# A change to a kernel

A Trainium2 kernel in Tile. Each change is traced through the code before it is run; then its result is given, and at the end why.

## The inputs

From the reference program:

~~~python
kernel_name = 'mk_decoder_postln_d4_seqx_r4_3a42c5'
~~~

The reference program's inputs, by name, type and shape:

~~~text
x: float32 [2, 1024, 256]
ctx_768: float32 [2, 154, 192]
mask_BxS2_bk0: bool [2, 154]
L0_attn_keys: float32 [4, 512, 256]
L0_attn_values: float32 [4, 512, 256]
L0_attn_attn_mask: bool [4, 512]
L0_attn_mu_r: float32 [256]
L0_attn_mu_k: float32 [256]
L0_attn_mu_v: float32 [256]
L0_attn_mu_g: float32 [256]
L0_attn_mu_a: float32 [256]
L0_attn_mu_d: float32 [256]
L0_attn_dA: float32 [256, 64]
L0_attn_dB: float32 [64, 256]
L0_attn_db: float32 [256]
L0_attn_aA: float32 [256, 64]
L0_attn_aB: float32 [64, 256]
L0_attn_ab: float32 [256]
L0_attn_gA: float32 [256, 64]
L0_attn_gB: float32 [64, 256]
L0_attn_rW1: float32 [256, 307]
L0_attn_rb1: float32 [307]
L0_attn_rW2: float32 [307, 256]
L0_attn_rb2: float32 [256]
L0_attn_kW1: float32 [256, 307]
L0_attn_kb1: float32 [307]
L0_attn_kW2: float32 [307, 256]
L0_attn_kb2: float32 [256]
L0_attn_vW1: float32 [256, 307]
L0_attn_vb1: float32 [307]
L0_attn_vW2: float32 [307, 256]
L0_attn_vb2: float32 [256]
L0_attn_oW1: float32 [256, 307]
L0_attn_ob1: float32 [307]
L0_attn_oW2: float32 [307, 256]
L0_attn_ob2: float32 [256]
L0_attn_rem_mult: float32 [256]
L0_attn_iclr_mix: float32 [256]
L0_attn_bonus_mult: float32 [256]
L0_attn_ln_g: float32 [256]
L0_attn_ln_b: float32 [256]
L0_xattn_wq: float32 [256, 256]
L0_xattn_bq: float32 [256]
L0_xattn_wk: float32 [192, 256]
L0_xattn_bk: float32 [256]
L0_xattn_wv: float32 [192, 256]
L0_xattn_bv: float32 [256]
L0_xattn_wo: float32 [256, 256]
L0_xattn_bo: float32 [256]
L0_ffn_rms_weight: float32 [256]
L0_ffn_gate_w: float32 [8, 256]
L0_ffn_w1: float32 [8, 896, 256]
L0_ffn_w2: float32 [8, 256, 896]
L0_ffn_w3: float32 [8, 896, 256]
L1_attn_Wq: float32 [256, 256]
L1_attn_Wkv: float32 [256, 512]
L1_attn_q_g: float32 [16]
L1_attn_q_b: float32 [16]
L1_attn_k_g: float32 [16]
L1_attn_k_b: float32 [16]
L1_attn_Wwin: float32 [256, 32]
L1_attn_bwin: float32 [32]
L1_attn_Wout: float32 [256, 256]
L1_xattn_Wq: float32 [256, 256]
L1_xattn_bq: float32 [256]
L1_xattn_Wk: float32 [192, 256]
L1_xattn_bk: float32 [256]
L1_xattn_Wv: float32 [192, 256]
L1_xattn_bv: float32 [256]
L1_xattn_Wo: float32 [256, 256]
L1_xattn_bo: float32 [256]
L1_ffn_w1: float32 [1024, 256]
L1_ffn_b1: float32 [1024]
L1_ffn_w2: float32 [256, 1024]
L1_ffn_b2: float32 [256]
L2_attn_q_w: float32 [256, 256]
L2_attn_kv_w: float32 [32, 256]
L2_attn_proj_w: float32 [256, 256]
L2_attn_proj_b: float32 [256]
L2_xattn_Wq: float32 [256, 256]
L2_xattn_bq: float32 [256]
L2_xattn_Wk: float32 [192, 256]
L2_xattn_bk: float32 [256]
L2_xattn_Wv: float32 [192, 256]
L2_xattn_bv: float32 [256]
L2_ffn_rW1: float32 [256, 1024]
L2_ffn_rb1: float32 [1024]
L2_ffn_rW2: float32 [1024, 1024]
L2_ffn_rb2: float32 [1024]
L2_ffn_rW3: float32 [1024, 8]
L2_ffn_rb3: float32 [8]
L2_ffn_eW1: float32 [8, 256, 1024]
L2_ffn_eb1: float32 [8, 1024]
L2_ffn_eW2: float32 [8, 1024, 256]
L2_ffn_eb2: float32 [8, 256]
L3_attn_Wq: float32 [256, 256]
L3_attn_Wkv: float32 [128, 256]
L3_attn_Wproj: float32 [256, 256]
L3_xattn_ln_x_g: float32 [192]
L3_xattn_ln_x_b: float32 [192]
L3_xattn_ln_l_g: float32 [256]
L3_xattn_ln_l_b: float32 [256]
L3_xattn_qn_g: float32 [64]
L3_xattn_kn_g: float32 [64]
L3_xattn_Wq: float32 [256, 256]
L3_xattn_Wkv: float32 [512, 192]
L3_xattn_Wlkv: float32 [512, 256]
L3_xattn_Wo: float32 [256, 256]
L3_xattn_bo: float32 [256]
L3_ffn_W1: float32 [1024, 256]
L3_ffn_b1: float32 [1024]
L3_ffn_W2: float32 [256, 1024]
L3_ffn_b2: float32 [256]
~~~

## The kernel

This version passes the check below. Parts that the changes do not touch are left out, as marked.

~~~python
from contextlib import ExitStack
import numpy as np
import concourse.bass as bass
import concourse.tile as tile
from concourse import mybir
from concourse._compat import with_exitstack
F = mybir.dt.float32
BF = mybir.dt.bfloat16
U8 = mybir.dt.uint8
I32 = mybir.dt.int32
AF = mybir.ActivationFunctionType
ALU = mybir.AluOpType
AX = mybir.AxisListType
B, S, D = 2, 1024, 256
T = B * S
NT = T // 128
TPB = S // 128
SK, DC = 154, 192
KH = SK // 2
H, HD = 16, 16
NCH = -(-H * SK // 128)
E0 = 307
NE = 8
CAP = 160
CH = CAP // 2
# ... lines 26 to 57 left out
ROWS, NROW = _offsets(_rows(), lambda n: n)
# ... lines 59 to 62 left out
def _constants():
# ... lines 64 to 74 left out
    parts = {
# ... lines 76 to 137 left out
class Decoder:
    def __init__(self, ctx, tc, ins, out):
        self.tc, self.nc, self.ins, self.out = tc, tc.nc, ins, out
# ... lines 141 to 160 left out
        self.ident = self.k("ident")
        self.ones_row = self.k("ones")[0:1, :]
        self.flip = 0
    def k(self, name):
        w = dict(_CONST)[name]
        return self.cst[:, CST[name]:CST[name] + w]
# ... lines 167 to 169 left out
    def pa(self):
        return self.psa.tile([128, 512], F, name="pa")
    def pt(self):
        return self.pst.tile([128, 512], F, name="pt")
    def po(self):
        return self.pso.tile([128, 512], F, name="po")
    def copy(self, dst, src):
        self.flip ^= 1
        if self.flip:
            self.nc.scalar.copy(dst, src)
        else:
            self.nc.vector.tensor_copy(dst, src)
    def mm(self, out, pairs):
        n = len(pairs)
        for i, (l, r) in enumerate(pairs):
            self.nc.tensor.matmul(out, l, r, start=(i == 0), stop=(i == n - 1))
    def row_pair(self, row, m=128):
        return (self.ones_row[:, :m], row)
# ... lines 188 to 215 left out
        ps = self.pt()
# ... lines 217 to 235 left out
    def residual(self, i, ps):
        self.nc.vector.tensor_tensor(self.x[:, i], self.x[:, i], ps, ALU.add)
        self.stats(i)
    def stats(self, i):
        self.nc.vector.bn_stats(self.st[:, i], self.x[:, i])
        self.nc.vector.bn_aggr(self.mv[:, i], self.st[:, i])
# ... lines 242 to 279 left out
    def l0_attn(self, w, after_loads):
        nc, tc = self.nc, self.tc
        self.make_xT()
        with ExitStack() as cx:
            dram = cx.enter_context(tc.tile_pool(name="l0dram", bufs=1, space=bass.MemoryType.DRAM))
            scr = {}
            with tc.tile_pool(name="l0a", bufs=2) as p:
# ... lines 287 to 358 left out
        nc.scalar.activation(by_chunk(dec), cum, AF.Exp, scale=LD)
        nc.scalar.activation(by_chunk(inv), cum, AF.Exp, scale=-LD)
        nc.scalar.activation(sg, sg, AF.Exp, scale=LD)
# ... lines 362 to 385 left out
    def l0_scan(self, w, scr, cx):
# ... lines 387 to 395 left out
        for s in range(TPB):
# ... lines 397 to 411 left out
            for j in range(4):
                u, a = divmod(j, 2)
                A, AB = slice(64 * a, 64 * a + C), slice(64 * a, 64 * a + 64)
                for g in chains:
                    b, c = g
                    X = S4[g][:, j]
# ... lines 418 to 430 left out
                    add = p.tile([128, 128], F, name="add", bufs=4)
# ... lines 432 to 456 left out
        xm = p.tile([128, 2, B, 128], F, name="xg", bufs=1)
# ... lines 458 to 475 left out
        gate = p.tile([128, 2, B, 128], F, name="xg", bufs=1)
# ... lines 477 to 499 left out
    def masked_heads(self, dst, src, n):
        sh = [128, 8, n]
        self.nc.gpsimd.tensor_tensor(dst, src.unsqueeze(1).to_broadcast(sh),
                                     self.k("hmask").unsqueeze(2).to_broadcast(sh), ALU.mult)
    def xattn(self, w, after_loads, layer, clip):
# ... lines 505 to 507 left out
        with ExitStack() as cx:
            dram = cx.enter_context(tc.tile_pool(name="xadram", bufs=1, space=bass.MemoryType.DRAM))
            p1 = cx.enter_context(tc.tile_pool(name="xa1", bufs=1))
# ... lines 511 to 519 left out
            for i in range(NT):
# ... lines 521 to 538 left out
                flat = e.rearrange("p h k -> p (h k)")
# ... lines 540 to 569 left out
        ps = self.po()
        self.mm(ps[:, :D], [(oT[:, c], wo[:, c]) for c in range(2)] + ([self.row_pair(bo)] if bo is not None else []))
        self.residual(i, ps[:, :D])
    def top2(self, p, lg):
        nc = self.nc
        sh = [128, NT, NE]
        bc = lambda a: a.unsqueeze(2).to_broadcast(sh)
        desc = self.k("desc").unsqueeze(1).to_broadcast(sh)
# ... lines 578 to 598 left out
        m1, h1, m2, h2 = res
        return m1, m2, h1, h2
    def weigh(self, p, m1, m2, h1, h2):
        nc = self.nc
        sh = [128, NT, NE]
        cw = p.tile(sh, F, name="cw")
        t = p.tile(sh, F, name="t2t")
        nc.vector.tensor_tensor(cw, h1, m1.unsqueeze(2).to_broadcast(sh), ALU.mult)
        nc.vector.tensor_tensor(t, h2, m2.unsqueeze(2).to_broadcast(sh), ALU.mult)
        nc.vector.tensor_tensor(cw, cw, t, ALU.add)
        return cw
# ... lines 610 to 612 left out
    IF = 896
    def load_l0_ffn(self):
        s = self.slot()
        return {"gate": self.load(s, self.ins["L0f_gate"])}
    def l0_ffn(self, w, after_loads):
        nc, tc = self.nc, self.tc
        NB, NC = self.NB, self.IF // 128
        with ExitStack() as cx:
            dram = cx.enter_context(tc.tile_pool(name="f0dram", bufs=1, space=bass.MemoryType.DRAM))
            p1 = cx.enter_context(tc.tile_pool(name="f01", bufs=1))
            p = cx.enter_context(tc.tile_pool(name="f0", bufs=3))
            hd = dram.tile([T, D], F, name="hd")
            yd = dram.tile([2 * T + 128, D], F, name="yd")
# ... lines 626 to 630 left out
            for i in range(NT):
# ... lines 632 to 637 left out
                pl = self.po()
                self.mm(pl[:, :NE], [(self.xt(c, i), w["gate"][:, c]) for c in range(2)])
                self.copy(lg[:, i], pl[:, :NE])
                nc.gpsimd.tensor_tensor(self.x[:, i], self.x[:, i], self.x[:, i], ALU.add)
            m1, m2, h1, h2 = self.top2(p1, lg)
            with tc.tile_pool(name="f0b", bufs=1) as pb:
                widx, gidx, sidx = self.l0_blocks(pb, h1, h2)
                idx = p1.tile([128, 3, NB], I32, name="idx")
                for a, s in enumerate((widx, gidx, sidx)):
                    nc.vector.tensor_copy(idx[:, a], s)
            tot = p1.tile([128, NT], F, name="mtot")
            nc.vector.tensor_tensor(tot, m1, m2, ALU.add)
            nc.vector.reciprocal(tot, tot)
            nc.vector.tensor_tensor(m1, m1, tot, ALU.mult)
            nc.vector.tensor_tensor(m2, m2, tot, ALU.mult)
            after_loads()
            at = lambda a, j: bass.IndirectOffsetOnAxis(ap=idx[:, a, j:j + 1], axis=0)
            with tc.tile_pool(name="f0w", bufs=4) as pw:
                ready, hids = {}, {}
                def fetch(j):
                    wt = pw.tile([128, SLOT], F, name="ew")
                    nc.gpsimd.indirect_dma_start(wt, None, self.ins["L0f_w"], at(0, j))
                    xg = pw.tile([128, D], F, name="xg")
                    nc.gpsimd.indirect_dma_start(xg, None, hd[:, :], at(1, j))
                    ready[j] = wt, xg
# ... lines 663 to 668 left out
                def up(j):
                    wt, _, xgT = ready[j]
                    half = self.IF * 2
                    hid = p.tile([128, NC, 128], F, name="hid")
                    for m0, m1_ in ((0, 4), (4, NC)):
                        pa, pg = self.pa(), self.pa()
                        n = (m1_ - m0) * 128
                        for m in range(m0, m1_):
                            o = (m - m0) * 128
# ... lines 678 to 683 left out
                        nc.vector.tensor_tensor(hid[:, m0:m1_].rearrange("p m t -> p (m t)"), a[:, :n], pg[:, :n], ALU.mult)
                    hids[j] = hid
                def down(j):
                    wt, hid = ready.pop(j)[0], hids.pop(j)
                    w2 = wt[:, 4 * self.IF:].rearrange("p (m d) -> p m d", d=D)
                    ps = self.po()
                    self.mm(ps[:, :D], [(hid[:, m], w2[:, m]) for m in range(NC)])
                    y = p.tile([128, D], F, name="y")
                    nc.scalar.copy(y, ps[:, :D])
                    nc.gpsimd.indirect_dma_start(yd[:, :], at(2, j), y, None)
                for j in range(3):
                    fetch(j)
                turn(0)
                for j in range(NB + 1):
                    if j + 3 < NB:
                        fetch(j + 3)
                    if j < NB:
                        up(j)
                        if j + 1 < NB:
# ... lines 703 to 722 stand in the diff
        w["bwin"] = self.rows(s, "L1_attn_bwin", 32)
        w["gain"] = self.rows_all(s, "L1_attn_q_g", 32)
        w["bias"] = self.rows_all(s, "L1_attn_q_b", 32)
        return w
    def l1_attn(self, w, after_loads):
        nc, tc = self.nc, self.tc
        after_loads()
        self.make_xT()
        W = 17
        PADS = S + W - 1
        with ExitStack() as cx:
            dram = cx.enter_context(tc.tile_pool(name="w1dram", bufs=1, space=bass.MemoryType.DRAM))
            p1 = cx.enter_context(tc.tile_pool(name="w1a", bufs=1))
            kd = [dram.tile([PADS, D], F, name=f"kd{b}") for b in range(B)]
            vd = [dram.tile([PADS, D], F, name=f"vd{b}") for b in range(B)]
            q = p1.tile([128, NT, D], F, name="q")
            pen = p1.tile([128, NT, W, H], F, name="pen")
            with tc.tile_pool(name="w1b", bufs=2) as p, tc.tile_pool(name="w1c", bufs=1) as pb:
                zero = pb.tile([8, D], F, name="zero")
                nc.vector.memset(zero, 0.0)
                for b in range(B):
                    for t in (kd[b], vd[b]):
                        nc.sync.dma_start(t[0:8], zero)
                        nc.sync.dma_start(t[8 + S:16 + S], zero)
                kk = pb.tile([128, NT, D], F, name="kk")
                mean = pb.tile([128, NT, 2, H], F, name="mean")
                var = pb.tile([128, NT, 2, H], F, name="var")
                wp = pb.tile([128, NT, 2, H], F, name="wp")
                heads = lambda a: a.rearrange("p (h d) -> p h d", h=H)
                for i in range(NT):
                    b, r = divmod(i, TPB)
                    for n, dst, cols in (("Wq", q[:, i], 0), ("Wkv", kk[:, i], 0), ("Wkv", None, D), ("Wwin", None, 0)):
                        ps = self.pa()
                        if n == "Wwin":
                            self.mm(ps[:, :32], [(self.xt(c, i), w[n][:, c]) for c in range(2)] + [self.row_pair(w["bwin"])])
# ... lines 758 to 766 left out
                    for a, src in enumerate((q[:, i], kk[:, i])):
                        nc.vector.tensor_reduce(mean[:, i, a], heads(src), AX.X, ALU.add)
                        nc.vector.tensor_scalar(mean[:, i, a], mean[:, i, a], 1.0 / HD, None, ALU.mult)
                        nc.vector.tensor_tensor(heads(src), heads(src),
                                                mean[:, i, a].unsqueeze(2).to_broadcast([128, H, HD]), ALU.subtract)
                        sq = p.tile([128, D], F, name="sq")
                        nc.gpsimd.tensor_tensor(sq, src, src, ALU.mult)
                        nc.vector.tensor_reduce(var[:, i, a], heads(sq), AX.X, ALU.add)
                nc.scalar.activation(var, var, AF.Sqrt, scale=1.0 / HD, bias=self.eps5)
# ... lines 776 to 779 left out
                sh = [128, W, H]
                for i in range(NT):
                    for a, src in enumerate((q[:, i], kk[:, i])):
                        s3 = heads(src)
                        s3h = [128, H, HD]
                        nc.vector.tensor_tensor(s3, s3, var[:, i, a].unsqueeze(2).to_broadcast(s3h), ALU.mult)
                        for t, op in (("gain", ALU.mult), ("bias", ALU.add)):
                            nc.gpsimd.tensor_tensor(s3, s3, w[t][:, a * HD:(a + 1) * HD].unsqueeze(1).to_broadcast(s3h), op)
                    b, r = divmod(i, TPB)
                    nc.sync.dma_start(kd[b][8 + r * 128:136 + r * 128], kk[:, i])
                    nc.vector.tensor_tensor(pen[:, i], wp[:, i, 0].unsqueeze(1).to_broadcast(sh),
                                            self.k("rel").unsqueeze(2).to_broadcast(sh), ALU.subtract)
                    nc.gpsimd.tensor_tensor(pen[:, i], pen[:, i], wp[:, i, 1].unsqueeze(1).to_broadcast(sh), ALU.mult)
                    nc.scalar.activation(pen[:, i], pen[:, i], AF.Sigmoid, scale=-1.0)
            with tc.tile_pool(name="w1d", bufs=2) as p:
                sh = [128, W, H]
                for i in range(NT):
                    b, r = divmod(i, TPB)
                    win = {}
                    for n, t in (("k", kd[b]), ("v", vd[b])):
                        win[n] = p.tile([128, W, H, HD], F, name="win_" + n, bufs=2 if n == "k" else 1)
                        src = bass.AP(tensor=t.tensor, offset=t.offset + r * 128 * D, ap=[[D, 128], [1, W * D]])
                        nc.sync.dma_start(win[n].rearrange("p w h d -> p (w h d)"), src)
                    k3 = win["k"].rearrange("p w h d -> p w (h d)")
                    nc.vector.tensor_tensor(k3, k3, q[:, i].unsqueeze(1).to_broadcast([128, W, D]), ALU.mult)
                    s = p.tile([128, W, H], F, name="s")
                    nc.vector.tensor_reduce(s, win["k"], AX.X, ALU.add)
# ... lines 807 to 811 left out
                    nc.vector.tensor_reduce(mx, by_head, AX.X, ALU.max)
# ... lines 813 to 833 left out
        nc.vector.tensor_reduce(r, w, AX.X, ALU.add, apply_absolute_value=True)
        ps = self.po()
# ... lines 836 to 861 left out
    def l1_ffn(self, w, after_loads):
# ... lines 863 to 865 left out
        with ExitStack() as cx:
            p1 = cx.enter_context(tc.tile_pool(name="b1p", bufs=1))
# ... lines 868 to 878 left out
            for g in range(4):
# ... lines 880 to 901 left out
                for k in range(4):
# ... lines 903 to 907 left out
                    for m in range(2):
                        pt = self.pt()
# ... lines 910 to 913 left out
                    nc.gpsimd.tensor_tensor(self.x[:, i], self.x[:, i], w["b2"], ALU.add)
# ... lines 915 to 923 left out
    def l2_attn(self, w, after_loads):
# ... lines 925 to 927 left out
        W = 64
        with ExitStack() as cx:
            p1 = cx.enter_context(tc.tile_pool(name="la1", bufs=1))
# ... lines 931 to 938 left out
            for a in range(2):
                rows = slice(a * W, (a + 1) * W)
                self.copy(v[rows, :, a, 0:HD], ps[rows].rearrange("p (k d) -> p k d", d=HD))
                nc.gpsimd.memset(v[rows, :, a, HD:HD + 1], 1.0)
            kT = p1.tile([128, T], F, name="kT")
            for t0 in range(0, T, 512):
                ps = self.pa()
                self.mm(ps, [(w["k"][:, c], self.xT[:, c, t0:t0 + 512]) for c in range(2)])
                self.copy(kT[:, t0:t0 + 512], ps)
            qT = p1.tile([128, 2, T], F, name="qT")
            self.features(qT, w["q"], None, None)
            for i in range(NT):
# ... lines 951 to 953 left out
                for c in range(2):
# ... lines 955 to 960 left out
                    nc.vector.tensor_reduce(mx, s3, AX.X, ALU.max)
                    e = p.tile([128, 8, W], F, name="e")
                    nc.vector.tensor_tensor(e, s3, mx.unsqueeze(2).to_broadcast([128, 8, W]), ALU.subtract)
                    nc.scalar.activation(e, e, AF.Exp, scale=0.25)
                    pt = self.pt()
                    for h in range(4):
                        nc.tensor.transpose(pt[:, h * 128:(h + 1) * 128], e[:, 2 * h:2 * h + 2], self.ident)
                    self.copy(eT[:, c * 4:c * 4 + 4], pt.rearrange("p (h t) -> p h t", h=4))
                av = self.po()
# ... lines 970 to 974 left out
    def load_l2_xattn(self):
        s = self.slot()
        w = {m: self.load(s, self.ins[f"L2x_w{m}"], 128 if m == "q" else 96) for m in "qkv"}
        w["bv"] = self.rows(s, "L2_xattn_bv", D)
        return w
    def l2_xattn(self, w, after_loads):
# ... lines 981 to 983 left out
        with ExitStack() as cx:
            p1 = cx.enter_context(tc.tile_pool(name="lx1", bufs=1))
            p = cx.enter_context(tc.tile_pool(name="lx", bufs=2))
# ... lines 987 to 989 left out
            for b in range(B):
                for c in range(2):
                    ps = self.pa()
                    o = b * SK + c * KH
                    self.mm(ps[:KH, :D], [(self.ctxT[:, k, o:o + KH], w["v"][:96, k]) for k in range(2)]
                            + [self.row_pair(w["bv"], KH)])
                    self.copy(v[:, b, c], ps[:KH, :D])
            qT = p1.tile([128, 2, T], F, name="qT")
            self.features(qT, w["q"], AF.Identity, "L2_xattn_bq")
            for i in range(NT):
                b = i // TPB
# ... lines 1001 to 1004 left out
                nc.vector.tensor_reduce(mx, ps[:, :SK], AX.X, ALU.max)
                nc.vector.tensor_scalar(mx, mx, -1.0 / 16.0, None, ALU.mult)
                e = p.tile([128, SK], F, name="e")
                nc.scalar.activation(e, ps[:, :SK], AF.Exp, bias=mx, scale=1.0 / 16.0, accum_out=rs)
                nc.vector.reciprocal(rs, rs)
                pt = self.pt()
                for k in range(2):
                    nc.tensor.transpose(pt[:KH, k * 128:(k + 1) * 128], e[:, k * KH:(k + 1) * KH], self.ident)
                eT = p.tile([KH, 2, 128], F, name="eT")
                self.copy(eT, pt[:KH, 0:256].rearrange("p (k t) -> p k t", k=2))
                av = self.po()
                self.mm(av[:, :D], [(eT[:, k], v[:, b, k]) for k in range(2)])
                nc.vector.scalar_tensor_tensor(self.x[:, i], av[:, :D], rs, self.x[:, i], ALU.mult, ALU.add)
                self.stats(i)
    def load_l2_ffn(self):
        i = self.ins
        s = self.slot()
        w = {"rW1": self.load(s, i["L2f_rW1"]), "rW3": self.load(s, i["L2f_rW3"])}
        a = self.load(s, i["L2f_rW2"][:384])
        w["rb3"] = self.rows(s, "L2_ffn_rb3", NE)
        s = self.slot()
        b = self.load(s, i["L2f_rW2"][384:])
        w["rW2"] = [a[:, k] for k in range(3)] + [b[:, k] for k in range(5)]
        return w
    def load_expert2(self, e):
# ... lines 1030 to 1045 stand in the diff
                    ha = p.tile([128, MC, 512], F, name="ha")
                    hb = p.tile([128, MC, 512], F, name="hb")
                    for m in range(MC):
                        ps = self.pa()
                        self.mm(ps, [(w["rW1"][:, c, m * 128:(m + 1) * 128], self.xT[:, c, cols]) for c in range(2)])
                        nc.scalar.activation(ha[:, m], ps, AF.Relu, bias=self.col("L2_ffn_rb1", m))
                    for m in range(MC):
                        ps = self.pa()
                        self.mm(ps, [(w["rW2"][k][:, m * 128:(m + 1) * 128], ha[:, k]) for k in range(MC)])
                        nc.scalar.activation(hb[:, m], ps, AF.Relu, bias=self.col("L2_ffn_rb2", m))
                    for k in range(4):
                        ps = self.po()
                        self.mm(ps[:, :NE], [(hb[:, m, k * 128:(k + 1) * 128], w["rW3"][:, m]) for m in range(MC)]
                                + [self.row_pair(w["rb3"])])
# ... lines 1060 to 1132 stand in the diff
    def l3_attn(self, w, after_loads):
        nc, tc = self.nc, self.tc
        after_loads()
        self.make_xT()
        NH = 20
        with ExitStack() as cx:
            p1 = cx.enter_context(tc.tile_pool(name="r1", bufs=1))
            p = cx.enter_context(tc.tile_pool(name="r2", bufs=2))
            qT = p1.tile([128, 2, T], F, name="qT")
            kT = p1.tile([128, 2, T], F, name="kT")
            v = p1.tile([128, NT, 4, HD + 1], F, name="v")
            nc.gpsimd.memset(v, 1.0)
            table = lambda n, r: self.k(n)[:, r * HD:(r + 1) * HD].unsqueeze(1)
            for i in range(NT):
                r = i % TPB
# ... lines 1148 to 1151 left out
                nc.scalar.copy(qk.rearrange("p h d -> p (h d)"), ps[:, :NH * HD])
                nc.scalar.copy(v[:, i, :, 0:HD], ps[:, NH * HD:NH * HD + 64].rearrange("p (h d) -> p h d", h=4))
# ... lines 1154 to 1156 left out
                nc.vector.tensor_reduce(n, t, AX.X, ALU.add)
# ... lines 1158 to 1161 left out
                nc.vector.tensor_tensor(qk, qk, n.unsqueeze(2).to_broadcast([128, NH, HD]), ALU.mult)
# ... lines 1163 to 1168 left out
                nc.gpsimd.tensor_copy(kr, qk[:, 16:20].unsqueeze(2).to_broadcast([128, 4, 4, HD]))
                cols = slice(i * 128, (i + 1) * 128)
                self.copy(qT[:, :, cols], self.transpose_pair(qk[:, 0:16].rearrange("p h d -> p (h d)")))
                self.copy(kT[:, :, cols], self.transpose_pair(kr.rearrange("p a b d -> p (a b d)")))
            old = None
            for i in range(NT):
                r = i % TPB
# ... lines 1176 to 1178 left out
                av = self.po()
                src = [(kx, i, "own")] + ([(old, i - 1, "prev")] if r else [])
                for h0 in range(0, H, 4):
                    es = []
                    for t, j, m in src:
# ... lines 1184 to 1188 left out
                        nc.scalar.activation(e.rearrange("p h t -> p (h t)"), ps, AF.Exp, scale=0.25)
                        nc.vector.tensor_tensor(e, e, self.k(m).unsqueeze(1).to_broadcast([128, 4, 128]), ALU.mult)
                        es.append((e, j))
# ... lines 1192 to 1195 left out
    def load_l3_xattn(self):
        s = self.slot()
        w = {m: self.load(s, self.ins[f"L3x_{m}"], 96 if m == "Wkv" else 128) for m in ("Wq", "Wkv", "Wlkv", "Wo")}
        w["bo"] = self.rows(s, "L3_xattn_bo", D)
        return w
    def rms_heads(self, p, ps, rows):
# ... lines 1202 to 1206 left out
        nc.vector.tensor_reduce(n[:rows], o[:rows], AX.X, ALU.add)
# ... lines 1208 to 1210 left out
        nc.vector.tensor_tensor(o[:rows], t, n[:rows].unsqueeze(2).to_broadcast([rows, 4, 64]), ALU.mult)
        return o.rearrange("p h d -> p (h d)")
    def l3_xattn(self, w, after_loads):
# ... lines 1214 to 1218 left out
        with ExitStack() as cx:
            p1 = cx.enter_context(tc.tile_pool(name="x1", bufs=1))
            p = cx.enter_context(tc.tile_pool(name="x2", bufs=2))
# ... lines 1222 to 1235 left out
            for n in range(4):
                nc.vector.tensor_scalar(ctx[:, n], ctx[:, n], mv[:, n, 0:1], rs[:, n:n + 1], ALU.subtract, ALU.mult)
                pt = self.pt()
# ... lines 1239 to 1264 left out
            for b in range(B):
# ... lines 1266 to 1269 left out
                for n in range(10):
                    if n < 2:
                        rows, k0 = KH, n * KH
                        o = b * SK + k0
                        pairs = [(cT[:, c, o:o + KH], w["Wkv"][:96, c]) for c in range(2)]
                    else:
                        rows, k0 = 128, SK + (n - 2) * 128
                        pairs = [(self.xt(c, b * TPB + n - 2), w["Wlkv"][:, c]) for c in range(2)]
                    ps = self.pa()
                    self.mm(ps[:rows], pairs)
                    nc.scalar.copy(v[:rows, n], ps[:rows, D:2 * D])
                    kn = self.rms_heads(p, ps[:rows, :D], rows)
                    pt = self.pt()
                    for c in range(2):
                        nc.tensor.transpose(pt[:, c * 128:c * 128 + rows], kn[:rows, c * 128:(c + 1) * 128], self.ident[:rows, :rows])
                    k3 = pt[:, 0:256].rearrange("p (c t) -> p c t", c=2)[:, :, :rows]
# ... lines 1286 to 1291 left out
                for r in range(TPB):
                    self.l3_xattn_tile(p, b * TPB + r, b, qT, kT, kc, v, mrow, w)
        self.psum(4, 2, 2)
    def load_l3_ffn(self):
        s = self.slot()
        w = {m: self.load(s, self.ins[f"L3f_{m}"]) for m in ("W1", "W2")}
        w["raw1"] = s[0][:, 0:2048]
        w["raw2"] = s[0][:, 2048:4096]
        w["b2"] = self.rows(s, "L3_ffn_b2", D)
        return w
    def l3_ffn(self, w, after_loads):
# ... lines 1303 to 1305 left out
        with tc.tile_pool(name="t1", bufs=2) as p:
            self.ternary(p, w["raw1"], w["raw1"], 1024 * D, True)
            self.ternary(p, w["raw2"], w["raw2"], 1024 * D, True)
            for g in range(4):
# ... lines 1310 to 1314 left out
                for k in range(4):
                    ps = self.po()
                    self.mm(ps[:, :D], [(h[:, m, k * 128:(k + 1) * 128], w["W2"][:, m]) for m in range(8)] + [self.row_pair(w["b2"])])
                    self.residual(g * 4 + k, ps[:, :D])
    NB = 2 * NT + NE - 1
    def floor128(self, p, dst, src):
        nc = self.nc
        nc.vector.tensor_scalar(dst, src, 1.0 / 128.0, 0.498046875, ALU.mult, ALU.subtract)
        nc.vector.tensor_scalar(dst, dst, ROUND, None, ALU.add)
        nc.vector.tensor_scalar(dst, dst, -ROUND, None, ALU.add)
    def running_count(self, p, cnt, groups):
        nc = self.nc
        flat = lambda a: a.rearrange("p n e -> p (n e)")
        sh = [128, NT, NE]
        tot, place, before = p.tile(sh, F, name="tot"), p.tile(sh, F, name="place"), p.tile(sh, F, name="before")
        ps = self.pa()
        nc.tensor.matmul(ps[:, :NT * NE], self.k("ones"), flat(cnt), start=True, stop=True)
        pq = self.pa()
        nc.tensor.matmul(pq[:, :NT * NE], self.k("strict"), flat(cnt), start=True, stop=True)
        nc.vector.tensor_copy(flat(tot), ps[:, :NT * NE])
        n = NT // groups
        for b in range(groups):
            nc.vector.memset(before[:, b * n], 0.0)
            for r in range(1, n):
                i = b * n + r
                nc.vector.tensor_tensor(before[:, i], before[:, i - 1], tot[:, i - 1], ALU.add)
        nc.vector.tensor_tensor(flat(place), flat(before), pq[:, :NT * NE], ALU.add)
        return place, before, tot
    def l0_blocks(self, p, h1, h2):
        nc = self.nc
        NB, sh = self.NB, [128, NT, NE]
        cnt = p.tile(sh, F, name="cnt")
        nc.vector.tensor_tensor(cnt, h1, h2, ALU.add)
        place, before, tot = self.running_count(p, cnt, 1)
        n, nb, end = (p.tile([128, NE], F, name=a) for a in ("n", "nb", "end"))
        nc.vector.tensor_tensor(n, before[:, NT - 1], tot[:, NT - 1], ALU.add)
        nc.vector.tensor_scalar(n, n, 127.0, None, ALU.add)
        self.floor128(p, nb, n)
        nc.vector.tensor_copy(end[:, 0:1], nb[:, 0:1])
        for e in range(1, NE):
            nc.vector.tensor_tensor(end[:, e:e + 1], end[:, e - 1:e], nb[:, e:e + 1], ALU.add)
        blk = self.k("blk")
        full = p.tile([128, NB, NE], F, name="full")
        eb = p.tile([128, NB], F, name="eb")
        widx = p.tile([128, NB], I32, name="widx")
        s3 = [128, NB, NE]
        nc.vector.tensor_tensor(full, end.unsqueeze(1).to_broadcast(s3), blk.unsqueeze(2).to_broadcast(s3), ALU.is_le)
        nc.vector.tensor_reduce(eb, full, AX.X, ALU.add)
        nc.vector.tensor_scalar(eb, eb, float(NE - 1), 128.0, ALU.min, ALU.mult)
        nc.vector.tensor_scalar(widx, eb, self.k("tok")[:, 0:1], None, ALU.add)
# ... lines 1365 to 1384 stand in the diff
        G = 8
        for g in range(N2 // G):
            hot_r = p.tile([128, G, 128], F, name="hot_r", bufs=2)
            s5 = [128, G, 128]
            nc.vector.tensor_tensor(hot_r, self.k("slots")[:, 0:128].unsqueeze(1).to_broadcast(s5),
                                    two(pr)[:, g * G:(g + 1) * G].to_broadcast(s5), ALU.is_equal)
            for j in range(G):
                i = g * G + j
                nc.tensor.matmul(ps[:, :NB], hot_r[:, j], hot_b[:, i], start=(i == 0), stop=(i == N2 - 1))
        row, t = p.tile([128, NB], F, name="row"), p.tile([128, NB], F, name="rowt")
        sidx, gidx = p.tile([128, NB], I32, name="sidx"), p.tile([128, NB], I32, name="gidx")
        nc.vector.tensor_scalar(row, ps[:, :NB], self.k("tok")[:, 0:1], 2.0 * T, ALU.add, ALU.add)
        nc.vector.tensor_scalar(row, row, ROUND, None, ALU.add)
        nc.vector.tensor_scalar(row, row, -ROUND, None, ALU.add)
        nc.vector.tensor_copy(sidx, row)
        for lim in (2.0, 1.0):
# ... lines 1401 to 1407 stand in the diff
        PS = bass.MemoryType.PSUM
        self.psa, self.pst, self.pso = [cx.enter_context(self.tc.tile_pool(name=n, bufs=b, space=PS))
                                        for n, b in (("psa", a), ("pst", t), ("pso", o))]
    def psum_close(self):
        if self.psum_cx is not None:
            self.psum_cx.close()
        self.psum_cx = None
    def l3_xattn_tile(self, p, i, b, qT, kT, kc, v, mrow, w):
        nc = self.nc
        HW, NK = 64, SK + S
        tok = slice(i * 128, (i + 1) * 128)
        half = [slice(0, HW), slice(HW, 128)]
        oT = p.tile([128, 2, 128], F, name="oT")
        for c in range(2):
# ... lines 1422 to 1429 left out
            self.mm(pc3, [(qT[:, c, tok], kc[:, c]), self.row_pair(mrow[:, b])])
            m6 = p.tile([128, 2, 3], F, name="m6")
            mx = p.tile([128, 2], F, name="mx")
            for n in range(2):
                for a in range(2):
                    nc.vector.tensor_reduce(m6[:, a, n:n + 1], wide[a, n], AX.X, ALU.max)
            nc.vector.tensor_reduce(m6[:, :, 2], pc3, AX.X, ALU.max)
            nc.vector.tensor_reduce(mx, m6, AX.X, ALU.max, negate=True)
# ... lines 1438 to 1446 left out
            nc.vector.tensor_reduce(rs, s6, AX.X, ALU.add)
            nc.vector.reciprocal(rs, rs)
            ri = p.tile([128, 2, HW], F, name="ri")
            nc.gpsimd.tensor_copy(ri, rs.unsqueeze(2).to_broadcast([128, 2, HW]))
            eT = p.tile([128, 20, 128], F, name="eT")
            at = {}
            jobs = [(n, a) for n in range(2) for a in range(2)] + [(n, a) for a in range(2) for n in range(2, 10)]
            for g in range(5):
                pt = self.pt()
                rows = KH if g == 0 else 128
                for s, (n, a) in enumerate(jobs[g * 4:g * 4 + 4]):
                    k0 = n * KH if n < 2 else SK + (n - 2) * 128
                    nc.tensor.transpose(pt[:rows, s * 128:(s + 1) * 128], e[:, a, k0:k0 + rows], self.ident)
                    at[n, a] = eT[:rows, g * 4 + s]
                self.copy(eT[:rows, g * 4:g * 4 + 4], pt[:rows].rearrange("p (n t) -> p n t", n=4))
            av = self.po()
            for n in range(10):
                rows = KH if n < 2 else 128
                for a in range(2):
                    o = (2 * c + a) * HW
                    nc.tensor.matmul(av[half[a], 0:128], v[:rows, n, o:o + HW], at[n, a], start=(n == 0), stop=(n == 9))
            pr = self.pt()
            nc.tensor.transpose(pr[:, 0:128], ri.rearrange("p a d -> p (a d)"), self.ident)
            rT = p.tile([128, 128], F, name="rT")
            nc.scalar.copy(rT, pr[:, 0:128])
            nc.vector.tensor_tensor(oT[:, c], av[:, 0:128], rT, ALU.mult)
        ps = self.po()
        self.mm(ps[:, :D], [(oT[:, c], w["Wo"][:, c]) for c in range(2)] + [self.row_pair(w["bo"])])
        self.residual(i, ps[:, :D])
    def xattn_chunks(self):
        res = []
        for k in range(NCH):
            r = min(128, H * SK - k * 128)
            h0, h1 = k * 128 // SK, (k * 128 + r - 1) // SK
            res.append((h0, h1 - h0 + 1, r))
        return res
    def xattn_keys(self, w, layer, p1, p, dram):
# ... lines 1484 to 1489 left out
        for b in range(B):
            vd = dram.tile([NCH * 128, HD], F, name=f"vd{b}")
# ... lines 1492 to 1514 left out
    def l0_pairs(self, p, scr, dram, b, half, nv, bt, rk):
# ... lines 1516 to 1518 left out
        for c in range(2):
            for tt in range(4):
# ... lines 1521 to 1531 left out
                pt = self.pt()
                for i, src in enumerate((nv, rk)):
                    for u in range(2):
                        n = 4 * tt + 2 * u
                        o = i * 256 + u * 128
                        nc.tensor.transpose(pt[:, o:o + 128], src[:, c, n:n + 2].rearrange("p n a t -> p (n a t)"), self.ident)
                lgs = p.tile([128, 2, 8, C], F, name="lgs")
                nc.vector.tensor_tensor(lgs.rearrange("p u h t -> p (u h) t"), lg.rearrange("p (n t) -> p n t", t=C),
                                        self.k("later").unsqueeze(1).to_broadcast([128, 16, C]), ALU.mult)
# ... lines 1541 to 1544 left out
                nc.scalar.copy(pk, pt)
                gp = self.po()
# ... lines 1547 to 1552 left out
                for a in range(2):
                    A = slice(64 * a, 64 * a + C)
                    nc.scalar.copy(pk[A, 256:512], gp[A, 0:256])
                t = scr["pk", b, half * 4 + tt, c] = dram.tile([128, 512], F, name=f"pk{b}{half}{tt}{c}")
                nc.sync.dma_start(t, pk)
        self.l0_invert(p, scr, dram, b, half, ld)
    def l0_invert(self, p, scr, dram, b, half, ld):
        nc = self.nc
        C = self.CK
        flat = ld.rearrange("c t u a s x -> (c t u a) s x")
        li = p.tile([128, C, 2, C], F, name="li", bufs=1)
        mi = p.tile([128, C, 2, C], F, name="mi", bufs=1)
        for q in range(4):
            nc.sync.dma_start(li[32 * q:32 * q + 32].rearrange("p s h t -> p s (h t)"), flat[:, :, q * 64:(q + 1) * 64])
# ... lines 1567 to 1570 left out
        for s in range(C - 1):
            n = C - 1 - s
            sh = [128, s + 1, 2, n]
            pr = p.tile([128, 512], F, name="pr")
            prod = pr[:, 0:(s + 1) * 2 * n].rearrange("p (c h t) -> p c h t", c=s + 1, h=2)
            nc.vector.tensor_tensor(prod, li[:, s, :, s + 1:].unsqueeze(1).to_broadcast(sh),
                                    mi[:, 0:s + 1, :, s].unsqueeze(3).to_broadcast(sh), ALU.mult)
            dst = mi[:, 0:s + 1, :, s + 1:]
            nc.vector.tensor_tensor(dst, dst, prod, ALU.subtract)
        md = scr["md", b, half] = dram.tile([2, 4, 2, 2, C, 256], F, name=f"md{b}{half}")
        flat = md.rearrange("c t u a s x -> (c t u a) s x")
        for q in range(4):
            nc.sync.dma_start(flat[:, :, q * 64:(q + 1) * 64], mi[32 * q:32 * q + 32].rearrange("p s h t -> p s (h t)"))
    def l0_read(self, p, b, y, fm, pk, S4):
        nc = self.nc
        C = self.CK
        out = self.po()
        pd = self.pt()
        for i, n in enumerate(("d", "bonus")):
            for c in range(2):
                o = i * 256 + c * 128
                nc.tensor.transpose(pd[:, o:o + 128], fm[n][:, b, c], self.ident)
        db = p.tile([128, 512], F, name="db")
        nc.scalar.copy(db, pd)
        for c in range(2):
# ... lines 1596 to 1599 left out
            pt = self.pt()
            for u in range(2):
                nc.tensor.transpose(pt[:, u * 128:(u + 1) * 128], pk[g][:, 256 + u * 128:384 + u * 128], self.ident)
            tk = p.tile([128, 256], F, name="tk")
            nc.scalar.copy(tk, pt[:, 0:256])
            ps = self.pt()
            for j in range(4):
                nc.tensor.transpose(ps[:, j * 128:(j + 1) * 128], S4[g][:, j], self.ident)
            st = p.tile([128, 4, 128], F, name="st")
            nc.scalar.copy(st.rearrange("p j n -> p (j n)"), ps)
# ... lines 1610 to 1613 left out
                    nc.tensor.matmul(qy[64 * a:64 * a + 64, u * 256:(u + 1) * 256], tk[:, j * 64:(j + 1) * 64],
                                     rx[:, :, j * C:(j + 1) * C], start=True, stop=True)
            qs = p.tile([128, 2, 8, C], F, name="qs")
            nc.vector.tensor_tensor(qs.rearrange("p u h t -> p (u h) t"), qy.rearrange("p (n t) -> p n t", t=C),
                                    self.k("upto").unsqueeze(1).to_broadcast([128, 16, C]), ALU.mult)
            for j in range(4):
                u, a = divmod(j, 2)
                R, AB = slice(j * C, (j + 1) * C), slice(64 * a, 64 * a + 64)
                nc.tensor.matmul(out[R, c * 128:(c + 1) * 128], r[:, j * C:(j + 1) * C], st[:, j], start=True, stop=False)
                for h in range(8):
                    o = h * HD
                    nc.tensor.matmul(out[R, c * 128 + o:c * 128 + o + HD], qs[AB, u, h], pk[g][AB, u * 128 + o:u * 128 + o + HD],
# ... lines 1626 to 1631 stand in the diff
        loads = [getattr(self, "load_" + n) for n in self.LAYERS]
        w = loads[0]()
        for i, name in enumerate(self.LAYERS):
            nxt = []
            def after_loads(i=i, nxt=nxt):
                if i + 1 < len(loads):
                    nxt.append(loads[i + 1]())
            getattr(self, name)(w, after_loads)
            self.post_norm()
            w = nxt[0] if nxt else None
        for i in range(NT):
            self.nc.sync.dma_start(self.out[i * 128:(i + 1) * 128], self.x[:, i])
        self.psum_close()
@with_exitstack
def tile_decoder(ctx: ExitStack, tc: tile.TileContext, ins: dict, out: bass.AP):
    ctx.enter_context(tc.nc.allow_non_contiguous_dma(reason="strided feature-major scratch"))
    Decoder(ctx, tc, ins, out).run()
def kernel(**inputs):
# ... lines 1650 to 1652 left out
    arrays, ins = {}, {}
    for name, a in _layout(inputs).items():
        arrays[f"in_{name}_dram"] = a
        ins[name] = nc.dram_tensor(f"in_{name}_dram", a.shape, mybir.dt.from_np(a.dtype), kind="ExternalInput").ap()
    out = nc.dram_tensor("out_0_dram", (T, D), F, kind="ExternalOutput").ap()
    with tile.TileContext(nc) as tc:
        tile_decoder(tc, ins, out)
    r = run_bass_kernel_spmd(nc, [arrays], core_ids=[0])
    return r.results[0]["out_0_dram"].reshape(B, S, D)
~~~

## The check

Each version is built for the chip and then run in the instruction-level simulator with its race detector on. The run must end, and the outputs must be finite and agree with the reference within bounds. A version can fail by a data race, a semaphore race, a deadlock, NaN or inf, wrong values, a read of memory that it has not written, or a refusal by the build. The simulator fills memory that was never written with NaN and refuses most reads of bytes that still belong to an earlier tile. Tile gives a tile its slot at its first write; tiles of one tag take their slots in the order in which the code first writes them, while other ready work may be reordered; a deadlock over slots is found when the kernel is built. The race detector takes semaphore waits and drains, with what follows from them, as order. Queue order serves between TensorE's matmuls and transposes, except in the row-tile case below; on another engine it does not order a compute instruction's write after an earlier compute instruction's read, whatever the distance. It also counts as data races, when nothing orders them, two engines on one PSUM bank and 32-partition quadrant, reads included; two matmuls from different row tiles of one tiling mode into one bank and quadrant; and two Pool instructions in which different Q7 cores both read or both write the same 16 partitions, the cores being counted from each operand's start partition. A wait on an engine's compute instruction covers its earlier compute instructions. Most reads of SBUF or PSUM bytes last written under another tensor's name are refused, padding included.

## Change 1, to the kernel above

~~~diff
--- before.py
+++ after.py
@@ -703,20 +703,7 @@
                             turn(j + 1)
                     if j:
                         down(j - 1)
-            with tc.tile_pool(name="f0y", bufs=2) as py:
-                for g in range(NT // 4):
-                    ys = []
-                    for c in range(2):
-                        y = py.tile([128, 4, D], F, name=f"y{c}")
-                        o = c * T + g * 512
-                        nc.sync.dma_start(y, yd[o:o + 512].rearrange("(n p) d -> p n d", p=128))
-                        ys.append(y)
-                    for k in range(4):
-                        i = g * 4 + k
-                        nc.scalar.activation(ys[1][:, k], ys[1][:, k], AF.Copy, scale=m2[:, i:i + 1])
-                        nc.gpsimd.tensor_tensor(self.x[:, i], self.x[:, i], ys[1][:, k], ALU.add)
-                        nc.vector.scalar_tensor_tensor(self.x[:, i], ys[0][:, k], m1[:, i:i + 1], self.x[:, i], ALU.mult, ALU.add)
-                        self.stats(i)
+            self.add_pairs(yd, m1, m2)
     def load_l1_attn(self):
         s = self.slot()
         w = {m: self.load(s, self.ins[f"L1a_{m}"]) for m in ("Wq", "Wkv", "Wwin", "Wout")}
@@ -1030,16 +1017,26 @@
         s = self.slot()
         w = [self.load(s, self.ins[f"L2f_{m}"][e]) for m in ("eW1", "eW2")]
         t, o = s
-        self.nc.sync.dma_start(t[0:1, o:o + D], self.ins["rows"][:, ROWS["L2_ffn_eb2"] + e * D:ROWS["L2_ffn_eb2"] + (e + 1) * D])
-        return w + [t[0:1, o:o + D]]
+        r = ROWS["L2_ffn_eb2"] + e * D
+        self.nc.sync.dma_start(t[:, o:o + D], self.ins["rows"][0:1, r:r + D].to_broadcast([128, D]))
+        return w + [t[:, o:o + D]]
     def l2_ffn(self, w, after_loads):
         nc, tc = self.nc, self.tc
         self.make_xT()
         HID, MC = 1024, 8
         sh = [128, NT, NE]
         with ExitStack() as cx:
+            dram = cx.enter_context(tc.tile_pool(name="m0", bufs=1, space=bass.MemoryType.DRAM))
             p1 = cx.enter_context(tc.tile_pool(name="m1", bufs=1))
+            xd = dram.tile([T, D], F, name="xd")
+            yd = dram.tile([2 * T + 128, D], F, name="yd2")
+            for g in range(4):
+                nc.sync.dma_start(xd[512 * g:512 * (g + 1)].rearrange("(n p) d -> p n d", p=128), self.x[:, 4 * g:4 * g + 4])
             lg = p1.tile(sh, F, name="lg")
+            zero = p1.tile([128, 4, D], F, name="zero")
+            nc.gpsimd.memset(zero, 0.0)
+            for g in range(2 * NT // 4):
+                nc.sync.dma_start(yd[512 * g:512 * (g + 1)].rearrange("(n p) d -> p n d", p=128), zero)
             with tc.tile_pool(name="m2", bufs=1) as p:
                 for g in range(4):
                     cols = slice(g * 512, (g + 1) * 512)
@@ -1060,73 +1057,49 @@
                         nc.vector.tensor_copy(lg[:, g * 4 + k], ps[:, :NE])
             ex = self.load_expert2(0)
             m1, m2, h1, h2 = self.top2(p1, lg)
-            cw = self.weigh(p1, m1, m2, h1, h2)
-            cnt = p1.tile(sh, F, name="cnt")
-            nc.vector.tensor_tensor(cnt, h1, h2, ALU.add)
-            flat = lambda a: a.rearrange("p n e -> p (n e)")
-            tot = p1.tile(sh, F, name="tot")
-            place = p1.tile(sh, F, name="place")
-            ps = self.pa()
-            nc.tensor.matmul(ps[:, :NT * NE], self.k("ones"), flat(cnt), start=True, stop=True)
-            nc.vector.tensor_copy(flat(tot), ps[:, :NT * NE])
-            before = p1.tile(sh, F, name="before")
-            for b in range(B):
-                nc.vector.memset(before[:, b * TPB], 0.0)
-                for r in range(1, TPB):
-                    i = b * TPB + r
-                    nc.vector.tensor_tensor(before[:, i], before[:, i - 1], tot[:, i - 1], ALU.add)
-            ps = self.pa()
-            nc.tensor.matmul(ps[:, :NT * NE], self.k("strict"), flat(cnt), start=True, stop=True)
-            nc.vector.tensor_tensor(flat(place), flat(before), ps[:, :NT * NE], ALU.add)
-            nc.vector.tensor_scalar(cnt, cnt, -4096.0, 4096.0, ALU.mult, ALU.add)
-            nc.vector.tensor_tensor(place, place, cnt, ALU.add)
-            s4 = [128, NE, CAP]
-            slots = self.k("slots").unsqueeze(1).to_broadcast(s4)
-            xd = p1.tile([128, NE, 2, B, CAP], F, name="xd")
+            idx = p1.tile([128, 2, 3 * NE], I32, name="idx")
             with tc.tile_pool(name="m3", bufs=1) as p:
-                for b in range(B):
-                    hot = p.tile([128, TPB, NE, CAP], F, name="hot")
-                    for r in range(TPB):
-                        nc.vector.tensor_tensor(hot[:, r], slots, place[:, b * TPB + r].unsqueeze(2).to_broadcast(s4), ALU.is_equal)
-                    for c in range(2):
-                        for e0, n in ((0, 3), (3, 3), (6, 2)):
-                            ps = self.pa()
-                            p3 = ps[:, :n * CAP].rearrange("p (e s) -> p e s", e=n)
-                            self.mm(p3, [(self.x[:, b * TPB + r, c * 128:(c + 1) * 128], hot[:, r, e0:e0 + n]) for r in range(TPB)])
-                            self.copy(xd[:, e0:e0 + n, c, b], p3)
+                for a, s in enumerate(self.l2_places(p, m1, m2, h1, h2)):
+                    nc.vector.tensor_copy(idx[:, a], s)
             p = cx.enter_context(tc.tile_pool(name="m4", bufs=2))
-            eo = p1.tile([CH, NE, B * 2, D], F, name="eo")
             NS = B * CAP
+            parts = ((0, 128), (128, 128), (256, NS - 256))
+            at = lambda a, j, n: bass.IndirectOffsetOnAxis(ap=idx[:n, a, j:j + 1], axis=0)
+            def fetch(e):
+                got = []
+                for k, (_, n) in enumerate(parts):
+                    xg = p.tile([128, D], F, name=f"xg{k}")
+                    nc.gpsimd.indirect_dma_start(xg[:n], None, xd[:, :], at(0, 3 * e + k, n))
+                    got.append(xg)
+                return got
+            got = fetch(0)
             for e in range(NE):
                 w1, w2, b2 = ex
                 if e + 1 < NE:
                     ex = self.load_expert2(e + 1)
                 else:
                     after_loads()
+                xe = p.tile([128, 2, NS], F, name="xe")
+                for k, (o, n) in enumerate(parts):
+                    pt = self.pt()
+                    for c in range(2):
+                        nc.tensor.transpose(pt[:, c * 128:c * 128 + n], got[k][:n, c * 128:(c + 1) * 128], self.ident[:n, :n])
+                    self.copy(xe[:, :, o:o + n], pt[:, 0:256].rearrange("p (c t) -> p c t", c=2)[:, :, 0:n])
+                if e + 1 < NE:
+                    got = fetch(e + 1)
                 h = p.tile([128, MC, NS], F, name="h")
                 for m in range(MC):
                     ps = self.pa()
-                    self.mm(ps[:, :NS], [(w1[:, c, m * 128:(m + 1) * 128], xd[:, e, c].rearrange("p b s -> p (b s)")) for c in range(2)])
+                    self.mm(ps[:, :NS], [(w1[:, c, m * 128:(m + 1) * 128], xe[:, c]) for c in range(2)])
                     nc.scalar.activation(h[:, m], ps[:, :NS], AF.Relu, bias=self.col("L2_ffn_eb1", e * MC + m))
-                for k in range(B * 2):
+                for k, (o, n) in enumerate(parts):
                     ps = self.po()
-                    self.mm(ps[:CH, :D], [(h[:, m, k * CH:(k + 1) * CH], w2[:, m]) for m in range(MC)] + [self.row_pair(b2, CH)])
-                    self.copy(eo[:, e, k], ps[:CH, :D])
-            for i in range(NT):
-                b = i // TPB
-                hot = p.tile([128, NE, CAP], F, name="hotw")
-                nc.vector.tensor_tensor(hot, slots, place[:, i].unsqueeze(2).to_broadcast(s4), ALU.is_equal)
-                nc.gpsimd.tensor_tensor(hot, hot, cw[:, i].unsqueeze(2).to_broadcast(s4), ALU.mult)
-                hotT = p.tile([CH, NE * 2, 128], F, name="hotT")
-                for g in range(4):
-                    pt = self.pt()
-                    for k in range(4):
-                        e, a = divmod(g * 4 + k, 2)
-                        nc.tensor.transpose(pt[:CH, k * 128:(k + 1) * 128], hot[:, e, a * CH:(a + 1) * CH], self.ident)
-                    self.copy(hotT[:, g * 4:g * 4 + 4], pt[:CH].rearrange("p (k t) -> p k t", k=4))
-                ps = self.po()
-                self.mm(ps[:, :D], [(hotT[:, e * 2 + a], eo[:, e, b * 2 + a]) for e in range(NE) for a in range(2)])
-                self.residual(i, ps[:, :D])
+                    self.mm(ps[:n, :D], [(h[:, m, o:o + n], w2[:, m]) for m in range(MC)])
+                    y = p.tile([128, D], F, name="y", bufs=3)
+                    nc.vector.tensor_tensor(y[:n], ps[:n, :D], b2[:n], ALU.add)
+                    out = bass.IndirectOffsetOnAxis(ap=idx[:n, 1, 3 * e + k:3 * e + k + 1], axis=0)
+                    nc.gpsimd.indirect_dma_start(yd[:, :], out, y[:n], None)
+            self.add_pairs(yd, m1, m2)
     def load_l3_attn(self):
         s = self.slot()
         return {m: self.load(s, self.ins[f"L3a_{m}"]) for m in ("Wq", "Wkv", "Wproj")}
@@ -1365,20 +1338,25 @@
         nc.vector.tensor_tensor(n, end, nb, ALU.subtract)
         nc.vector.tensor_scalar(n, n, 128.0, None, ALU.mult)
         nc.vector.tensor_tensor(place, place, n.unsqueeze(1).to_broadcast(sh), ALU.add)
-        pos, pb, pr, val = (p.tile([128, 2, NT], F, name=a) for a in ("pos", "pb", "pr", "val"))
+        pos, pb, pr = (p.tile([128, 2, NT], F, name=a) for a in ("pos", "pb", "pr"))
         for c, h in enumerate((h1, h2)):
             nc.vector.tensor_tensor(cnt, h, place, ALU.mult)
             nc.vector.tensor_reduce(pos[:, c], cnt, AX.X, ALU.add)
         self.floor128(p, pb, pos)
         nc.vector.scalar_tensor_tensor(pr, pb, -128.0, pos, ALU.mult, ALU.add)
+        gidx, sidx = self.pair_rows(p, pb, pr, NB)
+        return widx, gidx, sidx
+    def pair_rows(self, p, pb, pr, NB):
+        nc = self.nc
+        val = p.tile([128, 2, NT], F, name="val")
         for c in range(2):
             nc.vector.tensor_tensor(val[:, c], self.k("tok"), pr[:, c], ALU.subtract)
-        nc.vector.tensor_scalar(val[:, 0], val[:, 0], -2.0 * T, None, ALU.add)
-        nc.vector.tensor_scalar(val[:, 1], val[:, 1], -1.0 * T, None, ALU.add)
+            nc.vector.tensor_scalar(val[:, c], val[:, c], (c - 2.0) * T, None, ALU.add)
         N2 = 2 * NT
         hot_b = p.tile([128, N2, NB], F, name="hot_b")
         s4 = [128, N2, NB]
         two = lambda a: a.rearrange("p c n -> p (c n)").unsqueeze(2)
+        blk = self.k("blk")[:, 0:NB]
         nc.vector.tensor_tensor(hot_b, blk.unsqueeze(1).to_broadcast(s4), two(pb).to_broadcast(s4), ALU.is_equal)
         nc.vector.tensor_tensor(hot_b, hot_b, two(val).to_broadcast(s4), ALU.mult)
         ps = self.po()
@@ -1401,7 +1379,23 @@
             nc.vector.tensor_scalar(t, row, lim * T, -1.0 * T, ALU.is_ge, ALU.mult)
             nc.vector.tensor_tensor(row, row, t, ALU.add)
         nc.vector.tensor_copy(gidx, row)
-        return widx, gidx, sidx
+        return gidx, sidx
+    def add_pairs(self, yd, m1, m2):
+        nc = self.nc
+        with self.tc.tile_pool(name="pairs", bufs=2) as py:
+            for g in range(NT // 4):
+                ys = []
+                for c in range(2):
+                    y = py.tile([128, 4, D], F, name=f"y{c}")
+                    o = c * T + g * 512
+                    nc.sync.dma_start(y, yd[o:o + 512].rearrange("(n p) d -> p n d", p=128))
+                    ys.append(y)
+                for k in range(4):
+                    i = g * 4 + k
+                    nc.scalar.activation(ys[1][:, k], ys[1][:, k], AF.Copy, scale=m2[:, i:i + 1])
+                    nc.gpsimd.tensor_tensor(self.x[:, i], self.x[:, i], ys[1][:, k], ALU.add)
+                    nc.vector.scalar_tensor_tensor(self.x[:, i], ys[0][:, k], m1[:, i:i + 1], self.x[:, i], ALU.mult, ALU.add)
+                    self.stats(i)
     def psum(self, a, t, o):
         self.psum_close()
         cx = self.psum_cx = ExitStack()
@@ -1626,6 +1620,30 @@
                                      start=False, stop=(h == 7))
         nc.vector.tensor_tensor(y[:, b], out[:, 0:256], db[:, 0:256], ALU.mult)
         nc.gpsimd.tensor_tensor(y[:, b], y[:, b], db[:, 256:512], ALU.add)
+    def l2_places(self, p, m1, m2, h1, h2):
+        nc = self.nc
+        cnt = p.tile([128, NT, NE], F, name="cnt")
+        nc.vector.tensor_tensor(cnt, h1, h2, ALU.add)
+        place, _, _ = self.running_count(p, cnt, B)
+        rank, ex, pb, pr = (p.tile([128, 2, NT], F, name=a) for a in ("rank", "ex", "pb", "pr"))
+        desc = self.k("desc").unsqueeze(1).to_broadcast([128, NT, NE])
+        for c, (h, m) in enumerate(((h1, m1), (h2, m2))):
+            nc.vector.tensor_tensor(cnt, h, place, ALU.mult)
+            nc.vector.tensor_reduce(rank[:, c], cnt, AX.X, ALU.add)
+            nc.vector.tensor_tensor(cnt, h, desc, ALU.mult)
+            nc.vector.tensor_reduce(ex[:, c], cnt, AX.X, ALU.add)
+        drop = p.tile([128, 2, NT], F, name="drop")
+        nc.vector.tensor_scalar(drop, rank, float(CAP), None, ALU.is_ge)
+        for c, m in enumerate((m1, m2)):
+            nc.vector.tensor_tensor(pr[:, c], m, drop[:, c], ALU.mult)
+            nc.vector.tensor_tensor(m, m, pr[:, c], ALU.subtract)
+        nc.vector.tensor_scalar(rank[:, :, TPB:], rank[:, :, TPB:], float(CAP), None, ALU.add)
+        self.floor128(p, pb, rank)
+        nc.vector.scalar_tensor_tensor(pr, pb, -128.0, rank, ALU.mult, ALU.add)
+        nc.vector.scalar_tensor_tensor(pb, ex, -3.0, pb, ALU.mult, ALU.add)
+        nc.vector.tensor_scalar(pb, pb, 3.0 * NE, None, ALU.add)
+        nc.vector.scalar_tensor_tensor(pb, drop, -4096.0, pb, ALU.mult, ALU.add)
+        return self.pair_rows(p, pb, pr, 3 * NE)
     LAYERS = ("l0_attn", "l0_xattn", "l0_ffn", "l1_attn", "l1_xattn", "l1_ffn",
               "l2_attn", "l2_xattn", "l2_ffn", "l3_attn", "l3_xattn", "l3_ffn")
     def run(self):
~~~

### Trace

**Step 1. Hunks in order.**
- `l0_ffn`: the inline combine loop is replaced by `self.add_pairs(yd, m1, m2)`.
- `load_expert2`: the `eb2` row now goes to all 128 partitions of the slot at `o:o+D`.
- `l2_ffn` head: new DRAM tiles `xd` [2048, 256] and `yd2` [4224, 256], plus a `zero` tile and the DMAs that fill both.
- `l2_ffn` body: one-hot dispatch and combine are replaced by an `idx` table, gathers (`xg0`..`xg2`), transposes into `xe`, the two matmul layers, and scatters from `y`.
- `l0_blocks`: its tail becomes `pair_rows(p, pb, pr, NB)`.
- `add_pairs` and `l2_places` are new.

**Step 2. `l0_ffn` and `add_pairs`.** The body is the removed loop with the pool renamed. The call stands inside the `ExitStack`, so `dram` and `p1`, which hold `yd`, `m1` and `m2`, are still open. Each `y{c}` tag has two slots and one tile per `g`, so g=2 waits for readers of g=0 that were issued earlier. No cycle forms.

**Step 3. `pair_rows` for layer 0.** Are all names bound? `blk`, `val`, `N2` and `two` are made inside, `ps` and `sidx` follow, and `gidx, sidx` are returned. The new `(c - 2.0) * T` gives -4096 for c=0 and -2048 for c=1, equal to the two removed lines. `l0_blocks` still binds its own `blk` for `full`. `blk` broadcasts there to [128, NB, NE] with NB = 2*16+8-1 = 39, so the constant is 39 wide, and `[:, 0:39]` or `[:, 0:24]` stays inside it.

**Step 4. The bias in `load_expert2`.** Does the wider write overrun the slot? `eW1` occupies 2·1024 = 2048 columns and `eW2` 8·256 = 2048, so `o` is 4096 and the end 4352. `down` slices a `SLOT`-wide tile into 4·896 columns plus 7·256, which is 5376; whether the weight slots share that width is in left-out lines. The columns themselves are the old ones; only the partition count grew. The DRAM source repeats a row with step 0, and the DMA page lets a source repeat. `b2[:n]` starts at partition 0, as do `ps` and `y`; VectorE then has one PSUM and one SBUF input, which the Trainium skill's PSUM page permits.

**Step 5. Places by number.** `running_count(p, cnt, B)` has n = 8 and zeroes `before` at columns 0 and 8, so counts restart per batch as in the removed code. `rank` is the place under the one-hot. The old code dropped a pair whose place matched none of the 160 slots; `drop = rank >= 160` is the same rule. `pr[:, c]` briefly holds m·drop, and `m` loses it; later `pr` is rewritten in full. Batch 1 ranks gain 160.

`floor128`: rank 0 gives -0.498, rounded 0; 127 gives 0.494, rounded 0; 128 gives 0.502, rounded 1. Rank 319 gives 1.994, rounded 2, with `pr` 63. So a kept pair lies in 0..319 and block 2 uses only rows 0..63, matching `parts` of 128, 128, 64.

**Step 6. Block number.** `pb = -3*ex + pb + 24`. With `desc` equal to 8 - e, this is 3e + floor: e=0 yields 0..2, e=7 yields 21..23. With 7 - e it would be three too high. The constant is among left-out lines, so this stays open; nothing printed contradicts 8 - e, which fits the chosen `3.0 * NE`. Dropped pairs get -4096 and match no `blk`.

**Step 7. The row values.** For a matched slot r and token t, the sum is t - r - 4096 + 2048c, and adding r and 4096 gives t + 2048c: the correct `yd` row. An empty slot gives 4096 + r, at most 4223, the last row of `yd`. Within one scatter these rows differ, so the DMA page's unique-index rule holds. For `gidx` an empty slot loses 2048 twice and becomes r, a valid row of `xd`; c=1 rows lose 2048 once. `idx[:, 0]` is `gidx` and `idx[:, 1]` is `sidx`, each 24 wide, as used by `at(0, ...)` and by `idx[:n, 1, ...]`.

**Step 8. DRAM contents and order.** `xd` is filled for g = 0..3, 512 rows each, 2048 in all, token order n·128+p. `yd2` is zeroed for g = 0..7, 4096 rows, exactly the range `add_pairs` reads; pad rows are written only. Could a scatter land before the zero fill? The scatter names `yd[:, :]`, which overlaps every fill, and Tile derives a write-after-write wait from that. Successive scatters that share pad rows are ordered likewise, and the reads in `add_pairs` follow them. A dropped pair reads zero and has weight zero, so no NaN arises.

**Step 9. Expert loop.** e=0: `got` from `fetch(0)`. For k=2, n=64: the transpose input is [64, 128], the identity [64, 64], and the output `pt[:, c*128:c*128+64]`. The copy takes `[:, :, 0:64]`, so unwritten PSUM columns are not read. `xe` columns 0..319 are filled in three parts. `fetch(1)` takes the second slots. At e=1, `fetch(2)` needs the e=0 tiles, whose transposes stand earlier. At e=7 no fetch follows. The transposes' row tile starts at partition 0 in every case, so no pair of different row tiles meets in a bank. `y` has three slots, each released by its scatter; only `y[:n]` is written and read.

**Step 10. Weights and x.** `cw` was h1·m1 + h2·m2 without normalising, so `m1`, `m2` unscaled are right. The old combine added the weighted sum to `self.x` once; `add_pairs` adds the two weighted rows one after the other. The `xd` stores read `self.x` long before that write; Tile adds the write-after-read wait. The Pool compute operations, the memset of `zero` and the adds in `add_pairs`, span 128 partitions from 0, so cores keep their own partitions.

**Step 11. Space.** `m4` costs about 2·(3+2.5+10)+3 KiB = 34 KiB, `pairs` 16 KiB. The removed `xd`, `eo`, `hot` and `hotw` were larger. Space shrinks.

**Step 12. Weighing.** No fault closes on the printed lines. The riskiest new access is the scatter into `yd2` over the zero fill, closed by the whole-tensor operand `yd[:, :]`. The residue of doubt is the value of `desc` and the unseen slot width. The forecast is that the version passes.

Verdict before the run: it passes the check (chance of passing: 83 in 100).

### Result

The version passed the check. It also gave the right result on a Trainium2 chip.

## Why change 1 passed

A near version produced NaN or inf:

~~~text
NonfiniteError: yd2_19391 has 47616 nan elements, 36.328125%
~~~

From that version to this one:

~~~diff
--- before.py
+++ after.py
@@ -1034,4 +1034,8 @@
                 nc.sync.dma_start(xd[512 * g:512 * (g + 1)].rearrange("(n p) d -> p n d", p=128), self.x[:, 4 * g:4 * g + 4])
             lg = p1.tile(sh, F, name="lg")
+            zero = p1.tile([128, 4, D], F, name="zero")
+            nc.gpsimd.memset(zero, 0.0)
+            for g in range(2 * NT // 4):
+                nc.sync.dma_start(yd[512 * g:512 * (g + 1)].rearrange("(n p) d -> p n d", p=128), zero)
             with tc.tile_pool(name="m2", bufs=1) as p:
                 for g in range(4):
~~~

The easiest break is a pair beyond expert capacity. There are 2·2048 = 4096 pairs but only 8·2·160 = 2560 slots, so at least 1536 rows of `yd` below 4096 get no scatter. `l2_places` gives such a pair `drop`, the -4096 block shift matches no block, and no `sidx` names its row. `add_pairs` still loads every row and multiplies it by `m1` or `m2`.

The dropped weight is zeroed, but that protects only if the row is finite. The eight `nc.sync.dma_start(yd[512 * g:512 * (g + 1)]...` stores of `zero` cover 8·512 = 4096 rows, exactly what is read.

The near version lacks `zero` and those stores. Its message fits: 47616/256 = 186 whole rows, and 36.328125% makes the checked region 131072 elements, 512·256. That is the size of one `add_pairs` load, so likely that load met 186 unscattered rows; the message names no instruction.

The rule comes from the check: memory never written is NaN. The code supplies the rest, a read of every row. In `l0_ffn` nothing printed drops pairs: blocks are counted up to `NB` = 39. What the near version would do on a chip was not run.

The trace in hindsight. The forecast was right. Step 8 decided it: the fill covers "exactly the range `add_pairs` reads", and a dropped pair "reads zero and has weight zero". It did not count how many rows depend on this, at least 1536. Step 12 named the order of scatter and fill as the riskiest access; the near version shows the fill's presence matters as well.

Steps 4 and 6 rested on left-out lines, the slot width and `desc`. The passing result settles that the slot is wide enough and that the block numbers from `desc` are right.

To carry over. When dense dispatch becomes gather and scatter with capacity drops, check that every row the combine reads is written even if no scatter names it. A zero weight does not remove NaN from an unwritten row.
